# A change to a kernel

A Trainium2 kernel in raw Bass. Each change is traced through the code before it is run; then its result is given, and at the end why.

## The inputs

From the reference program:

~~~python
kernel_name = 'mk_audio_tower_d1_tok_audfeat1024_r4_a3ce44'
~~~

The reference program's inputs, by name, type and shape:

~~~text
x: float32 [64, 2, 4096]
L0_tok_W_embed: float32 [32, 2, 7]
L0_tok_b_embed: float32 [32]
L0_tok_W_proj: float32 [128, 512, 1]
L0_tok_b_proj: float32 [128]
L0_attn_W_in: float32 [256, 1024]
L0_attn_conv_w: float32 [512, 1, 4]
L0_attn_conv_b: float32 [512]
L0_attn_W_xproj: float32 [512, 33]
L0_attn_w_dt: float32 [512]
L0_attn_b_dt: float32 [512]
L0_attn_A_log: float32 [512, 16]
L0_attn_D_param: float32 [512]
L0_attn_W_out: float32 [512, 256]
L0_ffn_w_gate: float32 [256, 8]
L0_ffn_wi: float32 [8, 256, 512]
L0_ffn_wg: float32 [8, 256, 512]
L0_ffn_wo: float32 [8, 512, 256]
~~~

## The kernel

This version passes the check below. Parts that the changes do not touch are left out, as marked.

~~~python
from contextlib import ExitStack
import concourse.bass as bass
from concourse import mybir
ALU = mybir.AluOpType
ACT = mybir.ActivationFunctionType
AX_X = mybir.AxisListType.X
F32 = mybir.dt.float32
BF16 = mybir.dt.bfloat16
I32 = mybir.dt.int32
U32 = mybir.dt.uint32
P = 128
def audio_tower(nc, x, W_embed, b_embed, W_proj, b_proj, W_in, conv_w, conv_b, W_xproj, w_dt, b_dt, A_log,
                D_param, W_out, w_gate, wi, wg, wo, out):
    B, CI, L = x.shape
    CM, _, KW = W_embed.shape
# ... lines 16 to 18 left out
    C = L // DS
    WIN = DS + KW - 1
    KX = CI * WIN + 1
    DI = W_out.shape[0]
    NCH = DI // P
    NK = C // P
    S = A_log.shape[1]
    TAPS = conv_w.shape[2]
    R = 2 * S + 1
    E = w_gate.shape[1]
    H = wi.shape[2]
    NH = H // P
    GB = 4
# ... lines 32 to 43 left out
    with ExitStack() as ctx:
        def sb(name, shape, dt=F32):
            return ctx.enter_context(nc.sbuf_tensor(name, shape, dt))
        def sem(name):
            return ctx.enter_context(nc.semaphore(name))
        ident = sb("ident", [P, P])
        w_in_sb = sb("w_in_sb", [P, NK, 2 * DI])
        w_out_sb = sb("w_out_sb", [P, NCH, C])
        w_x3 = sb("w_x3", [P, NCH, 3 * R])
        w_gate_sb = sb("w_gate_sb", [P, NK, E])
        diag_d = sb("diag_d", [P, NCH, P])
        select = sb("select", [3 * R, R, P], BF16)
        w_eff = sb("w_eff", [KX, T])
        a_neg = sb("a_neg", [P, NCH, S])
        cw = sb("cw", [P, NCH, TAPS])
        cb = sb("cb", [P, NCH])
        wdt = sb("wdt", [P, NCH])
        bdt = sb("bdt", [P, NCH])
        dpar = sb("dpar", [P, NCH])
# ... lines 63 to 65 left out
        half = sb("half", [P, GB])
        ones_c = sb("ones_c", [P, 1])
        counts = sb("counts", [P, E])
# ... lines 69 to 90 left out
        bc3 = [sb(f"bc3_{i}", [3 * R, GT], BF16) for i in range(2)]
# ... lines 92 to 98 left out
        split = sb("split", [2 * R, GT])
# ... lines 100 to 127 left out
        ebase = sb("ebase", [P, E])
# ... lines 129 to 140 left out
        iota_p = sb("iota_p", [P, 1])
        XB = 4
        xg = [tap[i % 2][i // 2 * 2][:, :, :].rearrange("p b t -> p (b t)")[:, 0:ROW] for i in range(XB)]
        xgt = [xnt[0][:, i, 0:C] for i in range(2)]
        sg = [xn2t[:, i, :] for i in range(2)]
        act = [z[:, 2 + i, :] for i in range(2)]
        actt = [z[:, i, :] for i in range(2)]
        yt = [hres[0][:, i, :] for i in range(2)]
        tok_id = [sb(f"tok_id{i}", [P, 1], U32) for i in range(XB)]
        tok_w = [sb(f"tok_w{i}", [P, 1]) for i in range(XB)]
        psum = ctx.enter_context(nc.psum_tensor("psum", [P, 8, 512], F32))
        yacc = psum[:, 0:NCH, :]
        b_ps, c_ps = psum[:, 4, :], psum[:, 5, :]
        bank_a, bank_b = psum[:, 6, :], psum[:, 7, :]
        bank = [bank_a, bank_b]
        pg = [psum[:, 0, :], psum[:, 1, :]]
        pu = [psum[:, 2, :], psum[:, 3, :]]
        py = [psum[:, 4, 0:C], psum[:, 5, 0:C]]
        px, pt = psum[:, 6, :], psum[:, 7, :]
# ... lines 160 to 165 stand in the diff
        s_zero = sem("s_zero")
        s_set = sem("s_set")
        s_aexp = sem("s_aexp")
        s_wpt = sem("s_wpt")
        s_wptc = sem("s_wptc")
        s_weff = sem("s_weff")
        s_weffc = sem("s_weffc")
        x_loaded = [sem(f"x_loaded{i}") for i in range(2)]
        tx_full = sem("tx_full")
        tx_free = sem("tx_free")
        emb_full = sem("emb_full")
        emb_free = sem("emb_free")
        h_moved = sem("h_moved")
        xnt_full = sem("xnt_full")
        xnt_free = sem("xnt_free")
        xi_full = sem("xi_full")
        xi_free = sem("xi_free")
        z_full = sem("z_full")
        z_free = sem("z_free")
# ... lines 185 to 188 left out
        stat1 = sem("stat1")
        pow1 = sem("pow1")
# ... lines 191 to 228 left out
        scattered = sem("scattered")
        rows_left = sem("rows_left")
        dv = sem("dv")
        w_loaded = sem("w_loaded")
        tab_ready = sem("tab_ready")
        pad_ready = sem("pad_ready")
        padded = sem("padded")
        tile_loaded = [sem(f"tile_loaded{i}") for i in range(XB)]
        xg_turned = sem("xg_turned")
        xgt_ready = sem("xgt_ready")
        meta_ready = sem("meta_ready")
        gate_full = sem("gate_full")
        up_full = sem("up_full")
        silu_ready = sem("silu_ready")
        act_ready = sem("act_ready")
        at_full = sem("at_full")
        actt_ready = sem("actt_ready")
        y_full = sem("y_full")
        y_ready = sem("y_ready")
# ... lines 248 to 254 stand in the diff
        Z_BANK = [1, 1, 0, 1]
        ON_DVE = [n for n in range(S) if n not in ON_POOL]
        NP_, ND_ = len(ON_POOL), len(ON_DVE)
        def gn(g, n):
            return (g + 1, n - S) if n >= S else (g, n)
        def ahead(eng, s, value):
            if not (isinstance(value, int) and value <= 0):
                eng.wait_ge(s, value)
        passed = {name: sem(f"passed_{name}") for name in ("pe", "dve", "pool", "sp")}
        def apart(eng, name):
            eng.sem_inc(passed[name], 1)
        def load_x(sp, g, par):
            ahead(sp, tx_full, 2 * (g - 1))
            apart(sp, "sp")
            for b in range(GB):
                def win(first_row, rows_, cut, width):
                    at0 = first_row * DS - PAD + cut
                    src = x[bass.ds(g * GB + b, 1), :, at0:at0 + width]
                    return bass.AP(tensor=src.tensor, offset=src.offset,
                                   ap=[[DS, rows_], [L, CI], [1, width]])
                def cell(k, p0, p1, cut, width):
                    return xw[par][p0:p1, b, k, 0:CI * WIN].rearrange("p (c w) -> p c w", c=CI)[:, :, cut:cut + width]
                sp.dma_start(cell(0, 1, P, 0, WIN), win(1, P - 1, 0, WIN)).then_inc(x_loaded[par], 16)
                sp.dma_start(cell(0, 0, 1, PAD, WIN - PAD), win(0, 1, PAD, WIN - PAD)).then_inc(x_loaded[par], 16)
                sp.dma_start(cell(1, 0, P - 1, 0, WIN), win(P, P - 1, 0, WIN)).then_inc(x_loaded[par], 16)
                sp.dma_start(cell(1, P - 1, P, 0, WIN - PAD), win(2 * P - 1, 1, 0, WIN - PAD))\
                    .then_inc(x_loaded[par], 16)
        def conv(eng, g, c):
# ... lines 283 to 287 left out
            dst = xc[:, c, :].rearrange("p (b t) -> p b t", b=GB)
            eng.tensor_tensor(dst, t[3][:, :, :], t[2][:, :, :], ALU.add).then_inc(conv_part, 1)
            eng.wait_ge(conv_part, 2 * (NCH * g + c) + 1)
            eng.tensor_tensor(dst, dst, t[1][:, :, :], ALU.add).then_inc(conv_part, 1)
            eng.wait_ge(conv_part, 2 * (NCH * g + c) + 2)
            eng.tensor_tensor(dst, dst, t[0][:, :, :], ALU.add).then_inc(conv_ready, 1)
# ... lines 294 to 298 left out
        def _(sp):
# ... lines 300 to 302 left out
            sp.dma_start(bp_row, b_proj.rearrange("(a o) -> a o", a=1)).then_inc(s_emb, 16)
            sp.wait_ge(s_band0, 2)
            for s in range(DS):
                j, q = s // SPC, s % SPC
                dst = band[q * CM:(q + 1) * CM, j, 0:CI * WIN].rearrange("p (c w) -> p c w", c=CI)[:, :, s:s + KW]
                sp.dma_start(dst, W_embed).then_inc(s_emb, 16)
            for q in range(SPC):
                sp.dma_start(band[q * CM:(q + 1) * CM, :, KX - 1:KX],
                             b_embed.rearrange("(c a b) -> c a b", a=1, b=1).broadcast_to([CM, NJ, 1]),
                             allow_slow_non_contiguous=True)\
                    .then_inc(s_emb, 16)
            sp.wait_ge(s_set, 5)
            sp.dma_start(rows_dram[E * REG:E * REG + P, :], pad_row[:, :]).then_inc(padded, 16)
            def move_h(g, par):
                sp.wait_ge(emb_free, 2 * (g + 1))
                apart(sp, "sp")
                ahead(sp, h2_ready, 2 * (g - 1))
                sp.dma_start(hres[par][:, :, :], hnew[:, :, :]).then_inc(h_moved, 16)
            def store_h2(g):
# ... lines 322 to 328 stand in the diff
                    load_x(sp, g + 2, par)
                if not last:
                    move_h(g + 1, 1 - par)
                if not first:
                    store_h2(g - 1)
            move_h(0, 0)
            step(0, 0, True, True, False)
            with sp.Fori(1, G - 3, 2) as g:
                step(g, 1, False, True, False)
                step(g + 1, 0, False, True, False)
            step(G - 3, 1, False, True, False)
            step(G - 2, 0, False, False, False)
            step(G - 1, 1, False, False, True)
            def load_expert(e):
                gate_w = w_moe[:, e, 0:NK * H].rearrange("p (k h) -> p k h", k=NK)
                up_w = w_moe[:, e, NK * H:2 * NK * H].rearrange("p (k h) -> p k h", k=NK)
                down_w = w_moe[:, e, 2 * NK * H:].rearrange("p (k c) -> p k c", k=NH)
                sp.dma_start(gate_w, wg[e].rearrange("(k p) h -> p k h", p=P)).then_inc(w_loaded, 16)
                sp.dma_start(up_w, wi[e].rearrange("(k p) h -> p k h", p=P)).then_inc(w_loaded, 16)
# ... lines 348 to 367 left out
            def load_tile(i, k, first):
                if not first:
# ... lines 370 to 373 left out
            for k in range(XB):
                load_tile(k, k, True)
            with sp.Fori(XB, NT, XB) as i:
                for k in range(XB):
                    load_tile(i + k, k, False)
            sp.wait_ge(h2_stored, 16 * (G + 1))
            sp.wait_ge(added, 16 * NT)
        @block.gpsimd
        def _(pool):
            pool.memset(ident[:, :], 0.0).then_inc(s_ctmp, 1)
            pool.memset(select[:, :, :], 0.0).then_inc(s_ctmp, 1)
            pool.memset(below[:, :], 1.0).then_inc(s_ctmp, 1)
            pool.wait_ge(s_ctmp, 3)
            pool.affine_select(out=ident[:, :], in_=ident[:, :], compare_op=ALU.not_equal, fill=1.0, base=0,
                               pattern=[[-1, P]], channel_multiplier=1).then_inc(s_const, 1)
            pool.affine_select(out=below[:, :], in_=below[:, :], compare_op=ALU.is_gt, fill=0.0, base=0,
                               pattern=[[1, P]], channel_multiplier=-1).then_inc(s_const, 1)
            for q in range(3):
# ... lines 392 to 397 stand in the diff
                      allow_small_or_imprecise_dtypes=True).then_inc(s_const, 1)
            pool.iota(jlim[:, :], pattern=[[P, TOKENS // P]], base=0, channel_multiplier=0,
                      allow_small_or_imprecise_dtypes=True).then_inc(s_const, 1)
            pool.iota(tile_no[:, :], pattern=[[1, NT]], base=0, channel_multiplier=0,
                      allow_small_or_imprecise_dtypes=True).then_inc(s_const, 1)
            pool.iota(iota_p[:, :], pattern=[[0, 1]], base=0, channel_multiplier=1,
                      allow_small_or_imprecise_dtypes=True).then_inc(s_const, 1)
            pool.iota(tokf[:, :], pattern=[[P, GB]], base=0, channel_multiplier=1,
                      allow_small_or_imprecise_dtypes=True).then_inc(s_const, 1)
            pool.memset(half[:, :], -0.5).then_inc(s_const, 1)
            pool.memset(ones_bf[:, :], 1.0).then_inc(s_const, 1)
            def rsqrt(g, which, ready, done):
                pool.wait_ge(ready, g + 1)
                pool.tensor_tensor(rstd[:, which, :], mv[:, which, :, 1], half[:, :], ALU.pow).then_inc(done, 1)
            def make_dbx(g, n, par):
                k = ON_POOL.index(n)
                if k == 0:
                    pool.wait_ge(u_ready, g + 1)
# ... lines 416 to 418 left out
                pool.tensor_tensor(dBx[n % 2], u[par], rep.broadcast_to([P, NCH, GT]), ALU.mult).then_inc(dbx_pool, 1)
# ... lines 420 to 429 left out
                pool.wait_ge(scattered, 16 * 2 * GB * (g + 1))
                pool.sem_inc(rows_left, 1)
            def front(g, par):
                rsqrt(g, 0, stat1, pow1)
                rsqrt(g + 1, 0, stat1, pow1)
            def step(g, par, first, more, last):
                for n in range(S):
                    if n + 1 in ON_POOL:
                        make_dbx(g, n + 1, par)
                    if n == 6 and not first:
                        rsqrt(g - 1, 1, stat2, pow2)
                    if n in (2, 3, 4, 5) and not last:
                        conv(pool, g + 1, n - 2)
                    if n == 12 and not last:
                        add_delta(pool, g + 1, 1 - par)
                    if n in (13, 14, 15) and not first:
                        scatter(g - 1, n - 13)
                    if n == 14 and more:
                        rsqrt(g + 2, 0, stat1, pow1)
                if not first:
                    rows_gone(g - 1)
            front(0, 0)
            step(0, 0, True, True, False)
            with pool.Fori(1, G - 3, 2) as g:
                step(g, 1, False, True, False)
                step(g + 1, 0, False, True, False)
            step(G - 3, 1, False, True, False)
            step(G - 2, 0, False, False, False)
            step(G - 1, 1, False, False, True)
            rsqrt(G - 1, 1, stat2, pow2)
            for part in range(3):
                scatter(G - 1, part)
            pool.wait_ge(h2_stored, 16 * (G + 1))
            def add_tile(i, k, first):
                pool.wait_ge(y_ready, i + 1)
                if not first:
                    pool.wait_ge(added, 16 * i)
                apart(pool, "pool")
                pool.indirect_dma_start(
                    out=out.rearrange("b o l -> (b o) l"),
                    out_offset=bass.IndirectOffsetOnAxis(ap=tok_id[k][:, 0:1], axis=0), in_=yt[k % 2],
                    in_offset=None, bounds_check=TOKENS - 1, oob_is_err=False, compute_op=ALU.add).then_inc(added, 16)
            for k in range(XB):
                add_tile(k, k, k == 0)
            with pool.Fori(XB, NT, XB) as i:
                for k in range(XB):
# ... lines 476 to 499 stand in the diff
                    actq.wait_ge(conv_ready, NCH * g)
                nc.scalar.activation(xt[m], bank_a[0:KX, :], ACT.Copy).then_inc(tx_free, 1)
            def evac_h(g, m):
                actq.wait_ge(emb_full, 2 * g + m + 1)
                if m == 0:
                    ahead(actq, h_moved, 16 * g)
                    ahead(actq, xn_ready, g)
                dst = hnew[:, 2 * m:2 * m + 2, :].rearrange("p b c -> p (b c)")
                nc.scalar.activation(dst, bank[m], ACT.Copy).then_inc(emb_free, 1)
            def evac_xnt(g, par, k):
                actq.wait_ge(xnt_full, NK * g + k + 1)
                nc.scalar.activation(xnt[par][:, k, :], bank[k], ACT.Copy).then_inc(xnt_free, 1)
            def taps(g, c, bank_x):
                actq.wait_ge(xi_full, NCH * g + c + 1)
                ahead(actq, conv_ready, NCH * g + c - 1)
                src = bank_x.rearrange("p (b t) -> p b t", b=GB)
                for k in range(TAPS):
                    d = TAPS - 1 - k
                    if d == 0:
                        nc.scalar.activation(tap[c % 2][k][:, :, :], src, ACT.Identity, scale=cw[:, c, k:k + 1],
                                             bias=cb[:, c:c + 1]).then_inc(xi_free, 1)
                    else:
                        nc.scalar.activation(tap[c % 2][k][:, :, d:T], src[:, :, 0:T - d], ACT.Copy,
                                             scale=cw[:, c, k:k + 1])
# ... lines 524 to 534 left out
            def split_hi(g, par):
                actq.wait_ge(ssm_full, g + 1)
                ahead(actq, c_full, S * (g - 1))
                nc.scalar.activation(bc3[par][:, :], bank_a[0:3 * R, :], ACT.Copy).then_inc(hi_ready, 1)
            def split_mid(g, par):
                actq.wait_ge(rest_ready, g + 1)
                nc.scalar.activation(bc3[par][0:2 * R, :], split[:, :], ACT.Copy).then_inc(mid_ready, 1)
            def softplus_in(g, par, half_):
# ... lines 543 to 546 left out
                for c in range(NCH // 2 * half_, NCH // 2 * (half_ + 1)):
                    nc.scalar.activation(soft[:, c, :], bank_a, ACT.Abs, scale=wdt[:, c:c + 1], bias=bdt[:, c:c + 1])
                    last = nc.scalar.activation(delta[par][:, c, :], bank_a, ACT.Relu, scale=wdt[:, c:c + 1],
                                                bias=bdt[:, c:c + 1])
                if half_ == 1:
                    last.then_inc(draw_free, 1)
            def softplus_exp(g):
                actq.wait_ge(draw_free, g + 1)
                nc.scalar.activation(soft[:, :, :], soft[:, :, :], ACT.Exp, scale=-1.0).then_inc(sexp_ready, 1)
# ... lines 556 to 558 left out
            def copy_b(g, n, par):
                k = ON_POOL.index(n)
# ... lines 561 to 563 left out
            def exps(g, n, par):
                if n == 0:
                    actq.wait_ge(delta_ready, g + 1)
                ahead(actq, scan_done, S * g + n - 1)
                for c in range(NCH):
                    o = dA[n % 2][:, c, :].rearrange("p (b t) -> p b t", b=GB)[:, :, 1:T]
                    i = delta[par][:, c, :].rearrange("p (b t) -> p b t", b=GB)[:, :, 1:T]
                    last = nc.scalar.activation(o, i, ACT.Exp, scale=a_neg[:, c, n:n + 1])
                last.then_inc(dA_ready, 1)
            def evac_xn2t(g, k):
                actq.wait_ge(t_full, NK * g + k + 1)
                nc.scalar.activation(xn2t[:, k, :], bank_b, ACT.Copy).then_inc(xn2t_ready, 1)
            def router_exp(g):
                actq.wait_ge(lsub_ready, g + 1)
                nc.scalar.activation(ex[:, :, :], ex[:, :, :], ACT.Exp).then_inc(lexp_ready, 1)
            def front(g, par):
                for m in range(2):
                    evac_xt(g, m)
                for m in range(2):
# ... lines 583 to 588 stand in the diff
                    evac_h(g + 1, m)
                for c in range(NCH):
                    taps(g, c, bank[c % 2])
                silu_x(g)
                split_hi(g, par)
                split_mid(g, par)
                for half_ in range(2):
                    softplus_in(g, par, half_)
                softplus_exp(g)
                softplus_ln(g)
            def step(g, par, first, more, last):
                for n in range(S):
                    g2, n2 = gn(g, n + 2)
                    if n == 9 and not last:
                        split_mid(g + 1, 1 - par)
                    if n == 11 and not first:
                        router_exp(g - 1)
                    if not (last and n2 < 2):
                        exps(g2, n2, par if n2 >= 2 else 1 - par)
                        if n2 in ON_POOL:
                            copy_b(g2, n2, par if n2 >= 2 else 1 - par)
# ... lines 610 to 620 left out
                    if n in (8, 9) and not first:
# ... lines 622 to 644 left out
            actq.wait_ge(s_zero, 2)
            front(0, 0)
            actq.wait_ge(s_set, 6 + NCH + 1)
# ... lines 648 to 676 left out
            def tiles(i, first, last):
                for k in range(XB):
# ... lines 679 to 681 left out
                    if not (first and k == 0):
# ... lines 683 to 688 left out
            weigh(NT - 1, XB - 1)
        @block.vector
        def _(dve):
            dve.memset(band, 0.0).then_inc(s_band0, 1)
            dve.memset(e_last, 0.0).then_inc(s_band0, 1)
            dve.wait_ge(s_band0, 2)
            dve.memset(e_last[:, KX - 1:KX], 1.0).then_inc(s_set, 1)
            for i in range(2):
                dve.memset(xw[i][:, :, :, :], 0.0).then_inc(s_set, 1)
            dve.wait_ge(s_set, 3)
            dve.memset(xw[0][:, :, :, KX - 1:KX], 1.0)
            dve.memset(xw[1][:, :, :, KX - 1:KX], 1.0).then_inc(s_zero, 1)
            for i in range(2):
                for k in range(TAPS - 1):
                    dve.memset(tap[i][k][:, :, 0:TAPS - 1 - k], 0.0)
                for c in range(NCH):
                    last = dve.memset(dA[i][:, c, :].rearrange("p (b t) -> p b t", b=GB)[:, :, 0:1], 0.0)
            last.then_inc(s_zero, 1)
            dve.memset(pad_row[:, :], 0.0).then_inc(s_set, 1)
# ... lines 708 to 721 stand in the diff
                ins.then_inc(stat_step[which], 1)
                dve.wait_ge(stat_step[which], 2 * g + 1)
                apart(dve, "dve")
                for b in range(GB):
                    ins = nc.vector.bn_aggr(mv[:, which, b, :], stat[:, which, b, :])
                ins.then_inc(stat_step[which], 1)
                dve.wait_ge(stat_step[which], 2 * g + 2)
                nc.vector.tensor_scalar(mv[:, which, :, 1], mv[:, which, :, 1], EPS, None, ALU.add).then_inc(ready, 1)
            def norm1_stats(g):
                dve.wait_ge(emb_free, 2 * (g + 1))
                stats(g, 0, hnew, stat1)
            def norm1(g):
                dve.wait_ge(pow1, g + 1)
                ahead(dve, xnt_full, NK * g)
                for b in range(GB):
                    last = nc.vector.tensor_scalar(xn[:, b, :], hnew[:, b, :], mv[:, 0, b, 0:1],
                                                   rstd[:, 0, b:b + 1], ALU.subtract, ALU.mult)
                last.then_inc(xn_ready, 1)
            def split_rest(g, par):
                dve.wait_ge(hi_ready, g + 1)
                nc.vector.tensor_tensor(split[:, :], bank_a[0:2 * R, :], bc3[par][0:2 * R, :], ALU.subtract)\
                    .then_inc(rest_ready, 1)
            def split_lo(g, par):
                dve.wait_ge(mid_ready, g + 1)
                nc.vector.tensor_tensor(bc3[par][0:R, :], split[0:R, :], bc3[par][0:R, :], ALU.subtract)\
                    .then_inc(bc_ready, 1)
            def make_u(g, par):
                dve.wait_ge(delta_ready, g + 1)
                dve.wait_ge(xc_ready, g + 1)
                nc.vector.tensor_tensor(u[par], delta[par], xc, ALU.mult).then_inc(u_ready, 1)
            def make_dbx(g, n, par):
# ... lines 753 to 758 left out
                nc.vector.tensor_tensor(dBx[n % 2], u[par], rep.broadcast_to([P, NCH, GT]), ALU.mult)\
                    .then_inc(dbx_dve, 1)
            def scan(g, n):
                dve.wait_ge(dA_ready, S * g + n + 1)
                if n in ON_POOL:
                    dve.wait_ge(dbx_pool, NP_ * g + ON_POOL.index(n) + 1)
# ... lines 765 to 767 left out
                nc.vector.tensor_tensor_scan(flat(state), flat(dA[n % 2]), flat(dBx[n % 2]), 0.0,
                                             ALU.mult, ALU.add).then_inc(scan_done, 1)
            def times_c(g, n):
# ... lines 771 to 774 left out
                nc.vector.tensor_tensor(hc[n % 2], state, rep.broadcast_to([P, NCH, GT]), ALU.mult)\
                    .then_inc(hc_ready, 1)
            def gate_y(g):
# ... lines 778 to 780 left out
                nc.vector.tensor_tensor(yz[:, :, :], yacc, z[:, :, :], ALU.mult).then_inc(yz_ready, 1)
            def residual(g, par, m):
                dve.wait_ge(o_full, 2 * g + m + 1)
                if m == 0:
                    dve.wait_ge(h_moved, 16 * (g + 1))
                    dve.wait_ge(h2_stored, 16 * (g + 1))
                dst = h2[:, 2 * m:2 * m + 2, :].rearrange("p b c -> p (b c)")
                src = hres[par][:, 2 * m:2 * m + 2, :].rearrange("p b c -> p (b c)")
                nc.vector.tensor_tensor(dst, bank_b, src, ALU.add).then_inc(h2_ready, 1)
# ... lines 790 to 792 left out
            def norm2(g):
                dve.wait_ge(pow2, g + 1)
                dve.wait_ge(rows_left, g + 1)
                for k in range(2):
                    for b in range(GB):
                        last = nc.vector.tensor_scalar(row[k][:, b, 0:C], h2[:, b, :], mv[:, 1, b, 0:1],
                                                       rstd[:, 1, b:b + 1], ALU.subtract, ALU.mult)
# ... lines 800 to 810 left out
            def router_b(g):
# ... lines 812 to 816 left out
                nc.vector.tensor_tensor(gates[:, :, :], ex[:, :, :], bc(einv[:, :]), ALU.mult).then_inc(dv, 1)
                n = 4
                for k, src in ((0, gates), (1, g2)):
                    after(g, n)
                    nc.vector.tensor_reduce(m1[:, k, :], src[:, :, :], AX_X, ALU.max).then_inc(dv, 1)
                    after(g, n + 1)
                    nc.vector.tensor_tensor(eq[:, :, :], src[:, :, :], bc(m1[:, k, :]), ALU.is_equal).then_inc(dv, 1)
                    after(g, n + 2)
                    nc.vector.tensor_tensor(key[:, :, :], eq[:, :, :], key_w[:, :, :], ALU.mult).then_inc(dv, 1)
# ... lines 826 to 830 left out
                    if k == 0:
                        after(g, n)
                        nc.vector.scalar_tensor_tensor(out=g2[:, :, :], in0=oh[0][:, :, :], scalar=-2.0,
                                                       in1=gates[:, :, :], op0=ALU.mult, op1=ALU.add).then_inc(dv, 1)
# ... lines 835 to 845 left out
                assert n + 1 == 20
            def router_c(g):
                dve.wait_ge(n_full, g + 1)
                earlier = bank_b[:, 0:GB * E].rearrange("p (b e) -> p b e", b=GB)
                cb_ = counts[:, :].rearrange("p (a e) -> p a e", a=1).broadcast_to([P, GB, E])
                nc.vector.tensor_tensor(pos[:, :, :], earlier, cb_, ALU.add).then_inc(dv, 1)
                after(g, 21)
                nc.vector.tensor_tensor(counts[:, :], counts[:, :], bank_b[:, GB * E:(GB + 1) * E], ALU.add)\
                    .then_inc(dv, 1)
                n = 22
                for k in range(2):
                    nc.vector.tensor_tensor(eq[:, :, :], oh[k][:, :, :], pos[:, :, :], ALU.mult).then_inc(dv, 1)
                    after(g, n + 1)
                    nc.vector.tensor_reduce(slot_f[:, k, :], eq[:, :, :], AX_X, ALU.add).then_inc(dv, 1)
                    n += 2
                    after(g, n)
                nc.vector.tensor_copy(slot[:, :, :], slot_f[:, :, :]).then_inc(slot_ready, 1)
            def front(g, par):
# ... lines 864 to 869 stand in the diff
                split_lo(g, par)
                add_delta(dve, g, par)
                make_u(g, par)
# ... lines 873 to 880 stand in the diff
                    if n == 9 and not last:
# ... lines 882 to 887 stand in the diff
                        norm1_stats(g + 2)
                    if n == 15 and not last:
                        make_dbx(g + 1, 0, 1 - par)
                    times_c(g, n)
                    if not first:
                        if n == 7:
                            norm2(g - 1)
                        if n == 10:
                            router_a(g - 1)
                        if n == 11:
                            router_b(g - 1)
                        if n == 12:
                            router_c(g - 1)
                    if n == 8 and not last:
                        split_rest(g + 1, 1 - par)
                    if n == 13 and not last:
                        make_u(g + 1, 1 - par)
                    if n == 15 and more:
# ... lines 906 to 916 left out
            residual(G - 1, 1, 0)
            residual(G - 1, 1, 1)
# ... lines 919 to 925 left out
            nc.vector.tensor_copy(pad_at[:, :], counts[0:1, :]).then_inc(pad_ready, 1)
            nc.vector.tensor_tensor(ne[:, :], counts[0:1, :], ebase[0:1, :], ALU.subtract).then_inc(dv, 1)
# ... lines 928 to 935 left out
            nc.vector.tensor_tensor_scan(tend[:, :], ones_e[:, :], nt[:, :], 0.0, ALU.mult, ALU.add).then_inc(dv, 1)
# ... lines 937 to 943 left out
            nc.vector.tensor_tensor(cmp3, cmp2, nt_b, ALU.mult).then_inc(dv, 1)
# ... lines 945 to 948 left out
            nc.vector.tensor_scalar(b_of, e_of, float(REG), None, ALU.mult).then_inc(dv, 1)
            dve.wait_ge(dv, base + 10)
            nc.vector.scalar_tensor_tensor(out=r_of, in0=r_of, scalar=float(P), in1=b_of,
                                           op0=ALU.mult, op1=ALU.add).then_inc(dv, 1)
# ... lines 953 to 963 left out
            def gated(i, k):
# ... lines 965 to 968 left out
                nc.vector.tensor_tensor(act[k % 2], pu[k % 2], sg[k % 2], ALU.mult).then_inc(act_ready, 1)
# ... lines 970 to 974 left out
            def tiles(i, first, last):
                for k in range(XB):
                    if not (first and k == 0):
# ... lines 978 to 986 left out
        def _(pe):
            pe.wait_ge(s_emb, 16 * N_EMB)
            pe.wait_ge(s_const, 1)
            pe.wait_ge(s_set, 1)
            for j in range(NJ):
                last = nc.tensor.transpose(bank_a[:, j * T:(j + 1) * T], wp_sb[:, j * P:(j + 1) * P], ident[:, :])
# ... lines 993 to 998 left out
            def turn_x(g, par, m):
# ... lines 1000 to 1004 left out
                for q in range(4):
                    b, k = 2 * m + q // 2, q % 2
                    last = nc.tensor.transpose(bank_a[0:KX, q * P:(q + 1) * P], xw[par][:, b, k, :], ident[:, :])
# ... lines 1008 to 1011 left out
            def turn_xn(g, k):
                pe.wait_ge(xn_ready, g + 1)
                for b in range(GB):
                    last = nc.tensor.transpose(bank[k][:, b * T:(b + 1) * T], xn[:, b, k * P:(k + 1) * P], ident[:, :])
                last.then_inc(xnt_full, 1)
            def project(dst, par, c):
                for k in range(NK):
                    last = nc.tensor.matmul(dst, w_in_sb[:, k, c * P:(c + 1) * P], xnt[par][:, k, :],
# ... lines 1020 to 1029 left out
            def x_ssm(g):
                pe.wait_ge(xc_ready, g + 1)
                for c in range(NCH):
                    last = nc.tensor.matmul(bank_a[0:3 * R, :], w_x3[:, c, :], xc[:, c, :],
                                            start=(c == 0), stop=(c == NCH - 1))
                last.then_inc(ssm_full, 1)
            def replicate(dst, par, r):
                return nc.tensor.matmul(dst, select[:, r, :], bc3[par][:, :], start=True, stop=True)
# ... lines 1038 to 1040 left out
            def b_all(g, n, par):
                g0, n0 = (g, n - 1) if n else (g - 1, S - 1)
                if n0 in ON_POOL:
                    ahead(pe, b_copied, NP_ * g0 + ON_POOL.index(n0) + 1)
                else:
                    ahead(pe, dbx_dve, ND_ * g0 + ON_DVE.index(n0) + 1)
                replicate(b_ps, par, 1 + n).then_inc(b_full, 1)
# ... lines 1048 to 1050 left out
            def skip(g, c0, c1):
                for c in range(c0, c1):
                    last = nc.tensor.matmul(yacc[:, c, :], diag_d[:, c, :], xc[:, c, :], start=False, stop=False)
                if c1 == NCH:
                    last.then_inc(skip_done, 1)
            def add_state(g, n):
# ... lines 1057 to 1059 left out
                for c in range(NCH):
                    last = nc.tensor.matmul(yacc[:, c, :], ident[:, :], hc[n % 2][:, c, :], start=(n == 0),
                                            stop=(n == S - 1))
                last.then_inc(sum_done, 1)
            def project_out(g, m, b):
# ... lines 1065 to 1069 left out
                for c in range(NCH):
                    t0 = (2 * m + b) * T
                    last = nc.tensor.matmul(bank_b[:, b * C:(b + 1) * C], yz[:, c, t0:t0 + T], w_out_sb[:, c, :],
# ... lines 1073 to 1075 left out
            def turn_row(g, k):
# ... lines 1077 to 1080 left out
                for b in range(GB):
                    last = nc.tensor.transpose(bank_b[:, b * T:(b + 1) * T], row[0][:, b, k * P:(k + 1) * P],
                                               ident[:, :])
                last.then_inc(t_full, 1)
            def router(g):
                pe.wait_ge(xn2t_ready, NK * (g + 1))
                for b in range(GB):
                    for k in range(NK):
                        last = nc.tensor.matmul(bank_b[:, b * E:(b + 1) * E], xn2t[:, k, b * T:(b + 1) * T],
                                                w_gate_sb[:, k, :], start=(k == 0), stop=(k == NK - 1))
                last.then_inc(l_full, 1)
            def count(g):
                pe.wait_ge(mask_ready, g + 1)
                for b in range(GB + 1):
                    dst = bank_b[:, b * E:(b + 1) * E]
                    if b < GB:
                        last = nc.tensor.matmul(dst, below[:, :], mask[:, b, :], start=True, stop=(b == 0))
                    for b0 in range(b):
                        last = nc.tensor.matmul(dst, ones_bf[:, :], mask[:, b0, :], start=(b == GB and b0 == 0),
                                                stop=(b0 == b - 1))
                last.then_inc(n_full, 1)
            def front(g, par):
                for m in range(2):
                    turn_x(g, par, m)
                for m in range(2):
                    embed(g, m)
                pe.wait_ge(emb_free, 1)
                for m in range(2):
                    turn_x(g + 1, 1 - par, m)
                pe.wait_ge(tx_free, 4)
                for k in range(NK):
                    turn_xn(g, k)
# ... lines 1113 to 1125 stand in the diff
            def step(g, par, first, more, last):
# ... lines 1127 to 1132 stand in the diff
                        else:
                            pe.wait_ge(z_free, NCH * g)
                        turn_xn(g + 1, 0)
                    if n in (1, 2, 3, 4) and not last:
                        project_x(g + 1, 1 - par, n - 1)
                    if n == 7 and not last:
                        x_ssm(g + 1)
                    if n == 11 and more:
                        pe.wait_ge(draw_free, g + 2)
                        turn_x(g + 2, par, 0)
                    if n == 12 and more:
                        turn_x(g + 2, par, 1)
                    if n == 13 and more:
                        embed(g + 2, 0)
                    if n == 14:
                        if more:
                            pe.wait_ge(emb_free, 2 * g + 6)
# ... lines 1150 to 1155 stand in the diff
                        project_out(g - 1, (n - 2) // 2, n % 2)
                    if n == 6:
                        ahead(pe, h2_ready, 2 * g)
                        project_z(g, par, 0)
                    if n == 8 and not first:
                        pe.wait_ge(z_free, NCH * g + 1)
                        turn_row(g - 1, 0)
                    if n == 9 and not first:
                        turn_row(g - 1, 1)
                    if n == 10 and not first:
                        router(g - 1)
                    if n == 11:
                        if first:
                            pe.wait_ge(z_free, NCH * g + 1)
                        else:
                            pe.wait_ge(lsub_ready, g)
                        project_z(g, par, 1)
                    if n == 12 and not first:
                        pe.wait_ge(z_free, NCH * g + 2)
                        count(g - 1)
                    if n == 13 and more:
                        if first:
                            pe.wait_ge(z_free, 2)
                        else:
                            pe.wait_ge(slot_ready, g)
                        embed(g + 2, 1)
                    if n == 14:
                        if more:
                            pass
                        elif first:
                            pe.wait_ge(z_free, 2)
                        else:
                            pe.wait_ge(slot_ready, g)
# ... lines 1189 to 1196 stand in the diff
                        delta_raw(g + 1, 1 - par)
                    add_state(g, n)
                    if n == 0:
                        skip(g, 0, NCH // 2)
            front(0, 0)
            b_all(0, 0, 0)
            c_all(0, 0, 0)
            b_all(0, 1, 0)
            pe.wait_ge(s_set, 6 + NCH + 1)
            step(0, 0, True, True, False)
            with pe.Fori(1, G - 3, 2) as g:
                step(g, 1, False, True, False)
                step(g + 1, 0, False, True, False)
            step(G - 3, 1, False, True, False)
            step(G - 2, 0, False, False, False)
            step(G - 1, 1, False, False, True)
            for m in range(2):
                for b in range(2):
                    project_out(G - 1, m, b)
# ... lines 1216 to 1221 left out
            def turn_tile(i, k):
# ... lines 1223 to 1225 left out
                for q in range(NK):
                    last = nc.tensor.transpose(px[:, q * P:(q + 1) * P], xg[k][:, q * P:(q + 1) * P], ident[:, :])
                last.then_inc(xg_turned, 1)
            def hidden(i, k, e, base, dst, done):
                for q in range(NK):
                    w = w_moe[:, bass.ds(e, 1), base + q * H:base + (q + 1) * H].rearrange("p a h -> p (a h)")
                    last = nc.tensor.matmul(dst[k % 2], xgt[k % 2][:, q * P:(q + 1) * P], w,
                                            start=(q == 0), stop=(q == NK - 1))
                last.then_inc(done, 1)
            def turn_act(i, k):
# ... lines 1236 to 1238 left out
                for q in range(NH):
                    last = nc.tensor.transpose(pt[:, q * P:(q + 1) * P], act[k % 2][:, q * P:(q + 1) * P], ident[:, :])
# ... lines 1241 to 1253 left out
            def tiles(i, first, last):
                e = None
                for k in range(XB):
                    t = i + k
                    e_before = expert(t - 1) if k == 0 and not first else e if k else None
# ... lines 1259 to 1265 left out
                    if not (first and k == 0):
                        turn_act(t - 1, (k - 1) % XB)
                    hidden(t, k, e, NK * H, pu, up_full)
                    if not (first and k == 0):
# ... lines 1270 to 1297 left out
~~~

## The check

Each version is built for the chip and then run in the instruction-level simulator with its race detector on. The run must end, and the outputs must be finite and agree with the reference within bounds. A version can fail by a data race, a semaphore race, a deadlock, NaN or inf, wrong values, a read of memory that it has not written, or a refusal by the build. The simulator fills memory that was never written with NaN and refuses most reads of bytes that still belong to an earlier tile. The race detector takes semaphore waits and drains, with what follows from them, as order. Queue order serves between TensorE's matmuls and transposes, except in the row-tile case below; on another engine it does not order a compute instruction's write after an earlier compute instruction's read, whatever the distance. It also counts as data races, when nothing orders them, two engines on one PSUM bank and 32-partition quadrant, reads included; two matmuls from different row tiles of one tiling mode into one bank and quadrant; and two Pool instructions in which different Q7 cores both read or both write the same 16 partitions, the cores being counted from each operand's start partition. A wait on an engine's compute instruction covers its earlier compute instructions. Most reads of SBUF or PSUM bytes last written under another tensor's name are refused, padding included.

## Change 1, to the kernel above

~~~diff
--- before.py
+++ after.py
@@ -160,6 +160,7 @@
         s_emb = sem("s_emb")
         s_par = sem("s_par")
         s_wts = sem("s_wts")
+        s_win = sem("s_win")
         s_band0 = sem("s_band0")
         s_const = sem("s_const")
         s_ctmp = sem("s_ctmp")
@@ -248,7 +249,7 @@
         added = sem("added")
         N_EMB = 2 + DS + SPC
         N_PAR = 6
-        N_WTS = 6
+        N_WTS = 5
         X_PER = 16 * 4 * GB
         ROUTER = 26
         ON_POOL = [1, 6, 7, 8, 9, 10, 11, 12, 13, 14, 15]
@@ -322,7 +323,9 @@
                 sp.wait_ge(h2_ready, 2 * g + 2)
                 sp.dma_start(out[bass.ds(g * GB, GB), :, :].rearrange("b o l -> o b l"), h2[:, :, :])\
                     .then_inc(h2_stored, 16)
-            sp.dma_start(w_in_sb[:, :, :], W_in.rearrange("(k p) n -> p k n", p=P)).then_inc(s_wts, 16)
+            sp.wait_ge(s_zero, 1)
+            load_x(sp, 0, 0)
+            sp.dma_start(w_in_sb[:, :, :], W_in.rearrange("(k p) n -> p k n", p=P)).then_inc(s_win, 16)
             load_x(sp, 1, 1)
             def step(g, par, first, load, last):
                 if load:
@@ -392,6 +395,16 @@
                 pool.affine_select(out=select[:, :, :], in_=select[:, :, :], compare_op=ALU.not_equal, fill=1.0,
                                    base=-q * R, pattern=[[-1, R], [0, P]], channel_multiplier=1).then_inc(s_ctmp, 1)
                 pool.wait_ge(s_ctmp, 4 + q)
+            pool.dma_start(a_neg[:, :, :], A_log.rearrange("(c p) s -> p c s", p=P)).then_inc(s_par, 16)
+            for dst, src in ((cb, conv_b), (wdt, w_dt), (bdt, b_dt), (dpar, D_param)):
+                pool.dma_start(dst[:, :], src.rearrange("(c p) -> p c", p=P), allow_slow_non_contiguous=True)\
+                    .then_inc(s_par, 16)
+            pool.dma_start(cw[:, :, :], conv_w.rearrange("(c p) a k -> p c (a k)", p=P)).then_inc(s_par, 16)
+            for q in range(3):
+                pool.dma_start(w_x3[:, :, q * R:(q + 1) * R], W_xproj.rearrange("(c p) r -> p c r", p=P))\
+                    .then_inc(s_wts, 16)
+            pool.dma_start(w_out_sb[:, :, :], W_out.rearrange("(c p) n -> p c n", p=P)).then_inc(s_wts, 16)
+            pool.dma_start(w_gate_sb[:, :, :], w_gate.rearrange("(k p) n -> p k n", p=P)).then_inc(s_wts, 16)
             pool.iota(key_w[:, :, :], pattern=[[0, GB], [-1, E]], base=E, channel_multiplier=0,
                       allow_small_or_imprecise_dtypes=True).then_inc(s_const, 1)
             pool.iota(ebase[:, :], pattern=[[REG, E]], base=0, channel_multiplier=0,
@@ -476,24 +489,10 @@
                     add_tile(i + k, k, False)
         @block.scalar
         def _(actq):
-            actq.wait_ge(s_zero, 1)
-            load_x(actq, 0, 0)
-            actq.dma_start(a_neg[:, :, :], A_log.rearrange("(c p) s -> p c s", p=P)).then_inc(s_par, 16)
-            for dst, src in ((cb, conv_b), (wdt, w_dt), (bdt, b_dt), (dpar, D_param)):
-                actq.dma_start(dst[:, :], src.rearrange("(c p) -> p c", p=P), allow_slow_non_contiguous=True)\
-                    .then_inc(s_par, 16)
-            actq.dma_start(cw[:, :, :], conv_w.rearrange("(c p) a k -> p c (a k)", p=P)).then_inc(s_par, 16)
-            for q in range(3):
-                actq.dma_start(w_x3[:, :, q * R:(q + 1) * R], W_xproj.rearrange("(c p) r -> p c r", p=P))\
-                    .then_inc(s_wts, 16)
-            actq.dma_start(w_out_sb[:, :, :], W_out.rearrange("(c p) n -> p c n", p=P)).then_inc(s_wts, 16)
-            actq.dma_start(w_gate_sb[:, :, :], w_gate.rearrange("(k p) n -> p k n", p=P)).then_inc(s_wts, 16)
             actq.wait_ge(s_wpt, 1)
             actq.activation(wpt.rearrange("p j t -> p (j t)"), bank_a, ACT.Copy).then_inc(s_wptc, 1)
             actq.wait_ge(s_weff, 1)
             actq.activation(w_eff[:, :], bank_b[0:KX, 0:T], ACT.Copy).then_inc(s_weffc, 1)
-            actq.wait_ge(s_par, 16 * N_PAR)
-            actq.activation(a_neg[:, :, :], a_neg[:, :, :], ACT.Exp).then_inc(s_aexp, 1)
             def evac_xt(g, m):
                 actq.wait_ge(tx_full, 2 * g + m + 1)
                 if not (isinstance(g, int) and g < 2):
@@ -583,6 +582,8 @@
                     evac_h(g, m)
                 for m in range(2):
                     evac_xt(g + 1, m)
+                actq.wait_ge(s_par, 16 * N_PAR)
+                actq.activation(a_neg[:, :, :], a_neg[:, :, :], ACT.Exp).then_inc(s_aexp, 1)
                 for k in range(NK):
                     evac_xnt(g, par, k)
                 for m in range(2):
@@ -708,14 +709,6 @@
             dve.memset(ones_e[:, :], 1.0)
             dve.wait_ge(s_set, 4)
             dve.memset(pad_row[:, C:C + 1].bitcast(I32), TOKENS).then_inc(s_set, 1)
-            dve.wait_ge(s_par, 16 * N_PAR)
-            dve.wait_ge(s_aexp, 1)
-            dve.tensor_scalar(a_neg[:, :, :], a_neg[:, :, :], -1.0, None, ALU.mult).then_inc(s_set, 1)
-            dve.wait_ge(s_const, 10)
-            for c in range(NCH):
-                dve.tensor_scalar(diag_d[:, c, :], ident[:, :], dpar[:, c:c + 1], None, ALU.mult).then_inc(s_set, 1)
-            dve.tensor_copy(counts[:, :], ebase[:, :]).then_inc(s_set, 1)
-            dve.wait_ge(s_set, 6 + NCH + 1)
             def stats(g, which, src, ready):
                 for b in range(GB):
                     ins = nc.vector.bn_stats(stat[:, which, b, :], src[:, b, :])
@@ -864,6 +857,14 @@
                 for g0 in (g, g + 1):
                     norm1_stats(g0)
                     norm1(g0)
+                dve.wait_ge(s_par, 16 * N_PAR)
+                dve.wait_ge(s_aexp, 1)
+                dve.tensor_scalar(a_neg[:, :, :], a_neg[:, :, :], -1.0, None, ALU.mult).then_inc(s_set, 1)
+                dve.wait_ge(s_const, 10)
+                for c in range(NCH):
+                    dve.tensor_scalar(diag_d[:, c, :], ident[:, :], dpar[:, c:c + 1], None, ALU.mult).then_inc(s_set, 1)
+                dve.tensor_copy(counts[:, :], ebase[:, :]).then_inc(s_set, 1)
+                dve.wait_ge(s_set, 6 + NCH + 1)
                 for c in range(NCH):
                     conv(dve, g, c)
                 split_rest(g, par)
@@ -873,8 +874,6 @@
             def step(g, par, first, more, last):
                 for n in range(S):
                     scan(g, n)
-                    if n == 4 and not first:
-                        residual(g - 1, 1 - par, 0)
                     if n == 6 and not first:
                         residual(g - 1, 1 - par, 1)
                         norm2_stats(g - 1)
@@ -882,6 +881,8 @@
                         split_lo(g + 1, 1 - par)
                     if n + 1 in ON_DVE:
                         make_dbx(g, n + 1, par)
+                    if n == 4 and not first:
+                        residual(g - 1, 1 - par, 0)
                     if n == 0 and not first:
                         gate_y(g - 1)
                     if n == 14 and more:
@@ -1113,13 +1114,14 @@
                 for m in range(2):
                     pe.wait_ge(xnt_free, m + 1)
                     embed(g + 1, m)
-                pe.wait_ge(s_wts, 16 * N_WTS)
+                pe.wait_ge(s_win, 16)
                 for c in range(NCH):
                     if c < 2:
                         pe.wait_ge(emb_free, 3 + c)
                     else:
                         pe.wait_ge(xi_free, c - 1)
                     project(bank[c % 2], par, c).then_inc(xi_full, 1)
+                pe.wait_ge(s_wts, 16 * N_WTS)
                 x_ssm(g)
                 pe.wait_ge(s_const, 10)
                 delta_raw(g, par)
@@ -1127,6 +1129,10 @@
                 for n in range(S):
                     g2_, n2 = gn(g, n + 2)
                     g1, n1 = gn(g, n + 1)
+                    b_due = not (last and n2 < 2)
+                    b_first = n1 in ON_POOL
+                    if b_due and b_first:
+                        b_all(g2_, n2, par if n2 >= 2 else 1 - par)
                     if n == 0 and not last:
                         if first:
                             pe.wait_ge(draw_free, 1)
@@ -1150,6 +1156,8 @@
                         elif not last:
                             pe.wait_ge(draw_free, g + 2)
                         project_z(g, par, 2)
+                    if b_due and not b_first:
+                        b_all(g2_, n2, par if n2 >= 2 else 1 - par)
                     if n == 0 and not last:
                         turn_xn(g + 1, 1)
                     if n in (2, 3, 4, 5) and not first:
@@ -1189,8 +1197,6 @@
                         project_z(g, par, 3)
                     if n == 1:
                         skip(g, NCH // 2, NCH)
-                    if not (last and n2 < 2):
-                        b_all(g2_, n2, par if n2 >= 2 else 1 - par)
                     if not (last and n1 == 0):
                         c_all(g1, n1, par if n1 else 1 - par)
                     if n == 9 and not last:
~~~

### Trace

1. Hunks in order.
- `s_win` is a new semaphore.
- `N_WTS` goes from 6 to 5.
- SP gains `sp.wait_ge(s_zero, 1)` and `load_x(sp, 0, 0)`. `W_in` now counts on `s_win`.
- Pool gains eleven DMAs: a_neg, cb, wdt, bdt, dpar, cw (`s_par`); three w_x3, w_out_sb, w_gate_sb (`s_wts`).
- ACT loses those DMAs and the first load. Its in-place Exp of a_neg moves into `front`.
- The DVE set-up (a_neg times -1, diag_d, counts; `s_set`) moves into `front`, after both norm1 calls.
- DVE at n = 4: `residual(g - 1, 1 - par, 0)` now follows `make_dbx`.
- PE front: `s_win` before project, `s_wts` before `x_ssm`.
- PE step: `b_all` (bank 4) moves to the top of the step or to its middle.

2. Counts. Pool issues 1 + 4 + 1 = 6 DMAs on `s_par` (96 = 16 * N_PAR) and 3 + 1 + 1 = 5 on `s_wts` (80 = 16 * 5). `s_win` gets 16 from one DMA and PE waits for 16. Every wait takes the full total. The counts agree.

3. Are the Pool DMAs legal? They are plain SBUF loads with the same access patterns as before, and none transposes, which the skill reserves for SP and ACT. The destinations are named `sb` buffers. The small ones give about 128 * NCH short runs each. They sit after the `s_ctmp` waits and block nothing on Pool. Legal.

4. Could SP write xw before its memsets? DVE zeroes both xw, waits `s_set` 3, sets the ones column of xw[0], then that of xw[1] with `.then_inc(s_zero, 1)`. A wait on the latter covers the former. SP waits for `s_zero` 1 before either load, so xw[0] and xw[1] are both ordered. In `load_x` at g = 0 the value 2 * (0 - 1) is negative and is skipped. Group 2 adds to `x_loaded[0]` only after `tx_full` 2, when group 0 has been turned. SP's earlier `s_set` 5 needs only e_last, two xw, pad_row and its bitcast, all before any moved DVE wait. Closed.

5. Who reads parameters early? `taps` reads cw and cb on ACT, after ACT's own `s_par` 96 wait in `front`. `softplus_in` reads wdt and bdt later on ACT. DVE reads dpar after its own `s_par` wait. The printed use of a_neg in `exps` comes after `actq.wait_ge(s_set, 6 + NCH + 1)`. PE reads diag_d in `skip` after the same value. `s_set` still runs 1, 3, 4, 5, 6, 6 + NCH, 7 + NCH. `counts` is first needed in `router_c`. Exp to negation goes through `s_aexp`. Closed.

6. Does the new place in front deadlock? DVE runs stats(0), norm1(0), then needs `emb_free` 4 for stats(1). ACT runs evac_xt and evac_h of group 0, evac_xt(1), the Exp (needing only `s_par`, from Pool), evac_xnt(0) (needing xn_ready 1 through PE), then evac_h(1), giving 4. Pool reaches `rsqrt` without ACT's Exp. DVE then finishes norm1(1), finds `s_aexp` already incremented, and needs `s_const` 10, which comes from Pool before its front. Only then does it enter `conv`. ACT's `taps` for c = 2 waits `conv_ready` 1, which DVE can now give. No cycle.

7. Did the removed early DVE block also order reuse of views such as band and wpt? Formerly `s_aexp` implied that the w_eff evacuation was done. Now stats(0) waits `emb_free` 2, which ACT raises in program order after that evacuation. The aliases are left out, but that ordering survives for DVE's writes. ACT's `evac_xt` also follows the w_eff copy.

8. PE weights: `project` reads w_in_sb after `s_win`. w_x3 is first read in `x_ssm`, after `s_wts`; w_out_sb and w_gate_sb are read still later. Ordered.

9. Bank 4 overwrite. `b_all(g, n)` itself waits for the consumer of n - 1, `b_copied` or `dbx_dve`, so moving it does not weaken that order. Its operand: at n = 14 it reads bc3[1 - par] for group g + 1. `delta_raw(g + 1)` ran at n = 9; its body is left out, but where `more` holds the n = 11 wait `draw_free` g + 2 implies that group's softplus inputs were drawn, and in step G - 2, which has no such wait, the order rests on `delta_raw` itself. For `split_hi(g + 1)`, `c_full` S * g follows all of group g - 1's `b_all` in PE order. No race.

10. Does an earlier wait on PE close a cycle? At the top of step n, PE needs copy_b(n + 1), done in ACT step n - 1 after exps(n + 1), which needs scan n - 1.
- n = 0, g = 1: copy_b(1, 1) in ACT step 15 of group 0 needs `scan_done` 16; its dBx 15 comes from Pool, and all PE input is from step 15 or earlier.
- n = 10: copy 11 follows split_mid in ACT 9. That needs split_rest in DVE 8, hi_ready, and x_ssm from PE 7. Scan 9 follows the same DVE 8.
- n = 12: copy 13 follows router_exp in ACT 11; router_a needs PE 10.
- n = 14: copy 15 needs scan 13, after router_c, which needs count from PE 12.

None needs PE step n. Some ACT step lines are left out.

11. Middle placement, n = 1 to 4 and 15. At n = 4 PE waits `dbx_dve` for state 5 before `project_out(g - 1, 1, 0)`. DVE now does make_dbx(5), whose B row came from PE step 3, before residual 0, whose o_full came from PE step 3. Neither order can starve the other, even if project_out waits for residual 0. At n = 15, make_dbx(g + 1, 0) sits before times_c and needs b_full from PE 14. In the last group `b_due` is false for n = 14 and 15. Clear.

12. Does moving the residual drop an order that make_dbx(5) leaned on? make_dbx for 2, 3 and 4 runs the same function with no residual before it, so its left-out waits must serve alone there. Residual keeps its own `h_moved` and `h2_stored` waits, and residual 1 still comes at n = 6.

13. Weighing: no fault was found. The riskiest access is the early write of bank 4 at the step top, closed by `ahead(pe, b_copied, NP_ * g0 + ON_POOL.index(n0) + 1)` inside `b_all`. The remaining doubt is a cycle through unprinted ACT lines. The forecast is a pass.

Verdict before the run: it passes the check (chance of passing: 85 in 100).

### Result

The version failed with a data race.

~~~text
RaceCondition: Single-core race (core 0)
READ(half) without proper synchronization with prior op WRITE(half) which is Pool instruction #31, but this READ is only synchronized with Pool instructions through #13.
Prior Instruction I-751 :  PL Memset out=[dt.float32@half_set:[[4, 128], [1, 4]]] mode=Const constant=3204448256  update:S[s_const]++1
Current Instruction I-754 :  PL TensorTensor wait:S[stat1]>=1 out=[dt.float32@rstd_set:[[8, 128], [1, 4]]] in=[dt.float32@mv_set+1:[[16, 128], [2, 4]], dt.float32@half_set:[[4, 128], [1, 4]]] op=AluOpType.pow  update:S[pow1]++1
~~~

## Trying a fix

I-754, the `ALU.pow` of `rsqrt(0, 0, stat1, pow1)`, reads `half`, which Pool's memset I-751 (Pool instruction #31) wrote. The read waits only for `stat1` >= 1 and is ordered with Pool only through #13. Before the change, DVE passed `dve.wait_ge(s_const, 10)` before its first stats, so `stat1` carried the Pool constants. Moving that wait behind both `norm1` calls in DVE's `front` removed this order; Pool's own queue does not replace it. The increments of `s_const` are two selects, six iotas and two memsets: 10, with `half` the ninth. Pool needs a wait on them before its first `rsqrt`. Waiting for all 10 directly after `ones_bf` covers every later use of `half` too and leaves the moved DVE block in place. The printed DVE and PE uses of these constants keep their own waits.

~~~diff
--- before.py
+++ after.py
@@ -420,4 +420,5 @@
             pool.memset(half[:, :], -0.5).then_inc(s_const, 1)
             pool.memset(ones_bf[:, :], 1.0).then_inc(s_const, 1)
+            pool.wait_ge(s_const, 10)
             def rsqrt(g, which, ready, done):
                 pool.wait_ge(ready, g + 1)
~~~

The wait counts all ten `s_const` increments, each from an earlier Pool instruction that waits for no other engine, so it closes the race on `half` and cannot start a cycle. No increment remains that could race with it. The remaining risk is a second fault behind this one: an order that the early DVE block or the old place of `b_all` gave to a left-out line. That weighs moderately. Chance of passing: 85 in 100.

The patched version passed the check.

The run confirms that Pool's wait for `s_const` 10 closes the race, and no second fault showed in the check; the patched version was not run on a chip. The patch cures the fault and leaves the change whole. It also holds Pool until `ones_bf` is written, one increment past what `half` needs.

## Why change 1 failed

The deciding rule comes from the check: queue order serves between TensorE's matmuls and transposes, the row-tile case apart, and not between Pool's compute instructions, so a Pool compute read after a Pool compute write of the same bytes needs a wait, a drain or what follows from one. Before the change the order ran through DVE, which passed its wait on the constants before it raised `stat1`.

Harm on a chip is unclear. The Trainium skill warns of a Pool instruction that reads partitions a different core wrote in the preceding one. Here each core reads partitions it wrote itself, and another memset lies between.

The trace in hindsight. Step 7 asked what the removed DVE block had ordered, but followed only `s_aexp` and the reuse of views such as band and wpt. Its "that ordering survives" says nothing of another removed wait, `dve.wait_ge(s_const, 10)`.

Step 5 listed the readers of the parameters and closed without listing the readers of the Pool constants. Step 6 named `s_const` 10 in its new place, but only to test for a cycle. It also noted that "Pool reaches `rsqrt` without ACT's Exp", which holds, yet did not look at what `rsqrt` reads.

The printed lines were enough: `half` is written under `s_const`, `rsqrt` waits only on its `ready` semaphore, here `stat1`, and the moved block no longer stands before the first `stats`. Step 13's finding of no fault therefore fails, while the patched version shows that one wait on Pool was all the change lacked to pass the check.

To carry over. When a wait moves later on one engine, list every semaphore that engine raises between the old and new places, and check what their waiters took from the moved wait, including an engine's order against its own earlier writes.
